# A change to a kernel

A Trainium2 kernel in raw Bass. Each change is traced through the code before it is run; then its result is given, and at the end why.

## The inputs

From the reference program:

~~~python
kernel_name = 'mk_conv_preact_d1_conv_nchw128_r2_c775bd'
_drawn_inputs = setup_inputs
def setup_inputs(seed: int=0):
    np.random.seed(seed)
    _w = jnp.asarray
    def _rec_inputs():
        import jax
        import jax.numpy as jnp
        _gk = jax.random.key(seed)
        x = -0.0002091 + 1 * jax.random.normal(jax.random.fold_in(_gk, 1), (32, 64, 56, 56), jnp.float32)
        return x
    x = _rec_inputs()
    def _L0_conv_setup():
        import jax, jax.numpy as jnp
        import numpy as np
        from jax import lax
        BN_EPS = 1e-05
        W_BITS = 8
        def quantize_weight(w, bits):
            qmax = 2.0 ** (bits - 1) - 1.0
            scale = jnp.max(jnp.abs(w)) / qmax
            wq = jnp.round(w / scale) * scale
            return w + lax.stop_gradient(wq - w)
        def conv3x3(x, w, b):
            y = lax.conv_general_dilated(x, w, window_strides=(1, 1), padding=((1, 1), (1, 1)), dimension_numbers=('NCHW', 'OIHW', 'NCHW'))
            return y + b[None, :, None, None]
        def batchnorm(x, gamma, beta):
            mu = jnp.mean(x, axis=(0, 2, 3), keepdims=True)
            var = jnp.var(x, axis=(0, 2, 3), keepdims=True)
            xhat = (x - mu) * lax.rsqrt(var + BN_EPS)
            return gamma[None, :, None, None] * xhat + beta[None, :, None, None]
        key = jax.random.key(seed)
        ks = jax.random.split(key, 5)
        N, C, H, W = (32, 64, 56, 56)
        x = jax.random.normal(ks[0], (N, C, H, W), dtype=jnp.float32)
        w1 = jax.random.normal(ks[1], (C, C, 3, 3), dtype=jnp.float32) * 0.05
        b1 = jax.random.normal(ks[2], (C,), dtype=jnp.float32) * 0.01
        w2 = jax.random.normal(ks[3], (C, C, 3, 3), dtype=jnp.float32) * 0.05
        b2 = jax.random.normal(ks[4], (C,), dtype=jnp.float32) * 0.01
        return {'x': x, 'w1': w1, 'b1': b1, 'gamma1': jnp.ones((C,), jnp.float32), 'beta1': jnp.zeros((C,), jnp.float32), 'w2': w2, 'b2': b2, 'gamma2': jnp.ones((C,), jnp.float32), 'beta2': jnp.zeros((C,), jnp.float32)}
    _L0_conv_all = _L0_conv_setup()
    _L0_conv_in = {k: v for k, v in _L0_conv_all.items() if k in ('w1', 'b1', 'gamma1', 'beta1', 'w2', 'b2', 'gamma2', 'beta2')}
    del _L0_conv_all
    return {'x': x, 'L0_conv_w1': _L0_conv_in['w1'], 'L0_conv_b1': _L0_conv_in['b1'], 'L0_conv_gamma1': _L0_conv_in['gamma1'], 'L0_conv_beta1': _L0_conv_in['beta1'], 'L0_conv_w2': _L0_conv_in['w2'], 'L0_conv_b2': _L0_conv_in['b2'], 'L0_conv_gamma2': _L0_conv_in['gamma2'], 'L0_conv_beta2': _L0_conv_in['beta2']}
def setup_inputs(seed=0):
    import zlib
    import numpy as np
    out = dict(_drawn_inputs(seed))
    spreads = {'L0_conv_gamma1': (1.0, 0.2),
     'L0_conv_beta1': (0.0, 0.1),
     'L0_conv_gamma2': (1.0, 0.2),
     'L0_conv_beta2': (0.0, 0.1)}
    factors = {}
    for name, (base, spread) in spreads.items():
        noise = np.random.default_rng([zlib.crc32(name.encode()), seed]).standard_normal(out[name].shape)
        drawn = base * np.exp(spread * noise) if base else spread * noise
        out[name] = jnp.asarray(drawn.astype(out[name].dtype))
    for name, factor in factors.items():
        out[name] = (out[name] * factor).astype(out[name].dtype)
    return out
~~~

## The kernel

This version passes the check below. Parts that the changes do not touch are left out, as marked.

~~~python
from contextlib import ExitStack
import concourse.bass as bass
from concourse import mybir
F32 = mybir.dt.float32
F16 = mybir.dt.float16
BF16 = mybir.dt.bfloat16
U32 = mybir.dt.uint32
ALU = mybir.AluOpType
ACT = mybir.ActivationFunctionType
AX = mybir.AxisListType
P = 128
GN_EPS = 1e-5
BN_EPS = 1e-5
QMAX = 127.0
ROUND = 12582912.0
GN_SCALE = 512.0
GN_GAIN = GN_SCALE * 2.0 ** 0.5
BN_SCALE = 64.0
def conv_block_kernel(nc, x, w1, b1, g1, be1, w2, b2, g2, be2, out):
    NIMG, C, H, W = x.shape
    assert C == 64 and H == 56 and W == 56 and NIMG == 32
    NP = NIMG // 2
    PIX = H * W
    J = H // 2
    KB = J + 1
    AREA = 2 * KB * W
    RB = 7
    CH = RB * W
    NQ = J // RB
    NT = C * 9
    RES = 13
    SPILL = NP - RES
    LEAD = 2
    NJ = 2
    NPC = 5
    BUF = (0, 1, 2, 1)
    GN_CHUNK = 8 * W
    NGN = PIX // GN_CHUNK
    PAIR2 = [*range(SPILL, NP), *range(SPILL)]
    SLOT2 = [t + SPILL if t < RES - SPILL else t - (RES - SPILL) for t in range(NP)]
    PAIR3 = [*PAIR2[SPILL:2 * SPILL], PAIR2[NP - 1], *PAIR2[2 * SPILL:NP - 1], *PAIR2[:SPILL]]
    SLOT3 = [*SLOT2[SPILL:2 * SPILL], None, *SLOT2[2 * SPILL:NP - 1], *SLOT2[SPILL:2 * SPILL]]
    FREE = SLOT2[NP - 1]
    IN_PSUM = SPILL
    CUTS = [[0, CH, 2 * CH, 4 * CH, 6 * CH, PIX], [0, 4 * CH, PIX]] + [[0, PIX]] * (NP - 2)
    PARTS = [NQ + 1 if u == IN_PSUM else len(CUTS[u]) - 1 for u in range(NP)]
    FIRST = [sum(PARTS[:u]) for u in range(NP + 1)]
    XPARTS = [PARTS[u - 4] if 4 <= u < 6 else 1 for u in range(NP)]
    XCOUNT = [16 * sum(XPARTS[u % 4:u + 1:4]) for u in range(NP)]
    ACT_MADE = [*((t, j) for t in range(3) for j in range(1, 4)), (4, None)]
    SUMMED = [(4, 0), (4, 2), (4, 3)] + [(t, q) for t in range(5, 13) for q in (1, 0, 2, 3)] + [(13, 0), (13, 2), (14, 0), (14, 2), (15, 0)]
    BN_PLAN = {4: [(0, 0)], 5: [(0, 1), (0, 2)], 6: [(0, 3), (1, 0)], 7: [(1, 1), (1, 2)], 8: [(1, 3), (2, 0)],
               9: [(2, 1), (2, 2)], 10: [(2, 3), (3, 0)], 11: [(3, 1), (3, 2)], 12: [(3, 3)],
               14: [(4, 1), (13, 1), (13, 3), (14, 1)], 15: [(14, 3), (15, 1), (15, 2), (15, 3)]}
    BN_ORDER = [[r for t in sorted(BN_PLAN) for r in BN_PLAN[t]], [(t, q) for t in range(NP) for q in range(NQ)]]
    BN_GROUPS = ((16, 23, 24), (16, 32, 48, 60, 63, 64))
    assert sorted([*SUMMED, *BN_ORDER[0]]) == BN_ORDER[1]
    SPILL_AT = (6, 8, 10)
    LOAD_BEHIND = {0: (5,), 1: (6,), 2: (7, 8), 3: (9, 10), 4: (11,), 5: (12,)}
    with ExitStack() as ctx:
        def sb(name, shape, dt):
            return ctx.enter_context(nc.sbuf_tensor(name, shape, dt))
        def psum(name, shape, dt):
            return ctx.enter_context(nc.psum_tensor(name, shape, dt))
        def sem(name):
            return ctx.enter_context(nc.semaphore(name))
        y1_spill = nc.dram_tensor("y1_spill", [SPILL, P, AREA], F32, kind="Internal").ap()
        y2_spill = nc.dram_tensor("y2_spill", [SPILL, P, PIX], F32, kind="Internal").ap()
        slots = sb("slots", [P, RES, AREA], F32)
# ... lines 70 to 72 left out
        def part(n):
            nonlocal used
            used += n
            assert used <= AREA
            return xa[:, used - n:used]
# ... lines 78 to 93 left out
        wmat = [sb(f"wmat{n}", [P, 9, C], BF16) for n in (1, 2)]
        bn_avg = sb("bn_avg", [P, P], F32)
# ... lines 96 to 110 left out
        gn_b_all = sb("gn_b_all", [P, NP], F32)
        skip_s = sb("skip_s", [P, NP], F32)
        skip_b = sb("skip_b", [P, NP], F32)
        bn_tup = sb("bn_tup", [P, 4 * 2 * NQ, 6], F32)
        bn_mv = sb("bn_mv", [P, 2], F32)
        bn_acc = [sb(f"bn_acc{n}", [P, 2], F32) for n in (1, 2)]
        bn_w = sb("bn_w", [P, 2, 12], F32)
        bn_affine = sb("bn_affine", [P, 2, 2], F32)
        bn_sd = sb("bn_sd", [P, 2], F32)
        conv_ps = psum("conv_ps", [P, 3, 2, 512], F32)
        stat_ps = psum("stat_ps", [P, 512], F32)
        wt_ps = psum("wt_ps", [P, 2 * 512], BF16)
        weights_loaded = [sem(f"weights_loaded{n}") for n in (1, 2)]
        params_loaded = sem("params_loaded")
        consts_set = sem("consts_set")
        eye_made = sem("eye_made")
        ident_made = sem("ident_made")
        averages_made = sem("averages_made")
        setup_chain = sem("setup_chain")
        params_spread = sem("params_spread")
        params_ready = sem("params_ready")
# ... lines 132 to 155 left out
        round_done = [sem(f"round_done{n}") for n in (1, 2)]
# ... lines 157 to 162 left out
        bn_sums = [sem(f"bn_sums{n}") for n in (1, 2)]
        bn_combined = [sem(f"bn_combined{n}") for n in (1, 2)]
# ... lines 165 to 167 left out
        bn_coef_ready = [sem(f"bn_coef_ready{n}") for n in (1, 2)]
        halo_done = sem("halo_done")
        y1_spilled = [sem(f"y1_spilled{n}") for n in range(SPILL)]
        y1_loaded = [sem(f"y1_loaded{n}") for n in range(SPILL)]
        y2_spilled = [sem(f"y2_spilled{n}") for n in range(SPILL)]
        y2_loaded = [sem(f"y2_loaded{n}") for n in range(SPILL)]
        skip_coef = sem("skip_coef")
        x3_loaded = [sem(f"x3_loaded{b}") for b in range(4)]
        u_ready = sem("u_ready")
        sum_ready = sem("sum_ready")
        last_affine = sem("last_affine")
        out_ready = sem("out_ready")
        first_stored = [sem(f"first_stored{n}") for n in range(SPILL + 1)]
        out_stored = sem("out_stored")
        A1, B1, A2 = bn_w[:, 0, 8:9], bn_w[:, 0, 9:10], bn_w[:, 1, 8:9]
        def pair_view(t, i):
            return t[2 * i:2 * i + 2].rearrange("n c h w -> (n c) (h w)")
        def piece(ap, ph, j):
            flat = lambda a: a.rearrange("p s r w -> p s (r w)")
            if ph == 0:
# ... lines 188 to 192 left out
            return [flat(v[:, :, first:stop])]
        def whole(ap, ph):
            return ap[:, 0:PIX] if ph == 0 else ap
        def slot_of(ph, t):
            return slots[:, (t % RES) if ph == 0 else SLOT2[t]]
        def hi_of(t):
            return split[:, t % 2, 0]
        def lo_of(t):
            return split[:, t % 2, 1]
        def round_rows(slot, ph, q):
            if ph == 0:
                v = slot.rearrange("p (s m) -> p s m", s=2)[:, :, W:]
            else:
                v = slot[:, 0:PIX].rearrange("p (s m) -> p s m", s=2)
            return v[:, :, q * CH:(q + 1) * CH]
        x3_buffers = [slots[:, FREE, 0:PIX], *(
            split[:, k].rearrange("p h a -> p (h a)").bitcast(F32)[:, 0:PIX] for k in range(2)), xa[:, 0:PIX]]
        spread_ps = stat_ps[:, 0:C]
        params_ps = stat_ps[:, C:C + 6]
        combined_ps = stat_ps[:, CH + 8:CH + 10]
        def bank_of(ph, t, q, a):
            if (ph, t, q) == (1, NP - 1, NQ - 1):
                return (stat_ps[:, :], wt_ps[:, :].bitcast(F32))[a]
            return conv_ps[:, BUF[q], a]
        def part_of(ap, u, k):
            if u != IN_PSUM:
                return ap[:, CUTS[u][k]:CUTS[u][k + 1]]
            halves = ap.rearrange("p (s m) -> p s m", s=2)
            if k < NQ - 1:
                return halves[:, :, k * CH:(k + 1) * CH]
            return halves[:, k - (NQ - 1), (NQ - 1) * CH:NQ * CH]
        def sums_of(u, k):
            if u != IN_PSUM:
                return part_of(slots[:, SLOT3[u], 0:PIX], u, k)
            if k < NQ - 1:
                return conv_ps[:, BUF[k], :, 0:CH]
            return bank_of(1, NP - 1, NQ - 1, k - (NQ - 1))[:, 0:CH]
        block = ctx.enter_context(nc.Block())
        @block.sync
        def _(sp):
            for n in range(NGN):
                cols = slice(n * GN_CHUNK, (n + 1) * GN_CHUNK)
                sp.dma_start(slots[:, 0, cols], pair_view(x, 0)[:, cols]).then_inc(x0_loaded[n], 16)
            def load_in_quarters(t):
                n = PIX // 4
                for k in range(4):
                    sp.dma_start(slots[:, t, k * n:(k + 1) * n], pair_view(x, t)[:, k * n:(k + 1) * n]).then_inc(x_loaded[t], 16)
            for t in range(1, 4):
                load_in_quarters(t)
            sp.wait_ge(round_done[0], 1)
            load_in_quarters(4)
            for t in range(NP):
# ... lines 245 to 255 left out
                if t in SPILL_AT:
                    n = SPILL_AT.index(t)
                    sp.wait_ge(bn_seen[0], BN_ORDER[0].index((n, NQ - 1)) + 1)
                    sp.dma_start(y1_spill[n], slots[:, n]).then_inc(y1_spilled[n], 16)
                if t - 1 in SPILL_AT:
                    n = SPILL_AT.index(t - 1)
                    sp.wait_ge(y1_spilled[n], 16)
                    sp.dma_start(slots[:, n, 0:PIX], pair_view(x, RES + n)).then_inc(x_loaded[RES + n], 16)
            for t in range(SPILL):
                sp.wait_ge(evacuated[1], NQ * (t + 1))
                sp.dma_start(y2_spill[t], slots[:, SLOT2[t], 0:PIX]).then_inc(y2_spilled[t], 16)
            for t in range(SPILL):
                sp.wait_ge(evacuated[1], NQ * (t + SPILL + 1))
                sp.wait_ge(bn_seen[1], NQ * (t + 1))
                sp.wait_ge(y2_spilled[t], 16)
                sp.dma_start(slots[:, SLOT2[NP - SPILL + t]], y1_spill[t]).then_inc(y1_loaded[t], 16)
            sp.wait_ge(evacuated[1], NQ * (2 * SPILL + 1))
            sp.wait_ge(lo_ready[1], NQ)
            sp.dma_start(x3_buffers[3], pair_view(x, PAIR3[3])).then_inc(x3_loaded[3], 16)
            sp.wait_ge(lo_ready[1], NQ * NP)
            sp.dma_start(x3_buffers[0], pair_view(x, PAIR3[0])).then_inc(x3_loaded[0], 16)
            sp.wait_ge(round_done[1], NQ * (NP - 1))
            sp.dma_start(x3_buffers[1], pair_view(x, PAIR3[1])).then_inc(x3_loaded[1], 16)
            sp.wait_ge(round_done[1], NQ * NP)
            sp.dma_start(x3_buffers[2], pair_view(x, PAIR3[2])).then_inc(x3_loaded[2], 16)
            for u in range(NP):
                dst = pair_view(out, PAIR3[u])
                src = x3_buffers[3] if u == IN_PSUM else slots[:, SLOT3[u], 0:PIX]
                for k in range(PARTS[u]):
                    sp.wait_ge(out_ready, FIRST[u] + k + 1)
                    sp.dma_start(part_of(dst, u, k), part_of(src, u, k)).then_inc(first_stored[u] if u <= SPILL else out_stored, 16)
                    if u < 2:
                        sp.dma_start(part_of(x3_buffers[u], u, k), part_of(pair_view(x, PAIR3[u + 4]), u, k)).then_inc(x3_loaded[u], 16)
                if 1 <= u <= SPILL:
                    n = u - 1
                    sp.wait_ge(first_stored[n], 16 * PARTS[n])
                    sp.dma_start(slots[:, SLOT3[n], 0:PIX], y2_spill[n]).then_inc(y2_loaded[n], 16)
            sp.wait_ge(out_stored, 16 * (NP - 1 - SPILL))
        @block.gpsimd
        def _(pool):
            def evacuation_scale(n):
                pool.wait_ge(qscale_ready, n + 1)
                nc.gpsimd.tensor_scalar(evac_scale[:, n:n + 1], qscale[:, n:n + 1],
                                        1.0 / (GN_SCALE, BN_SCALE)[n], None, ALU.mult).then_inc(evac_scale_ready, 1)
                pool.wait_ge(evac_scale_ready, n + 1)
            nc.gpsimd.memset(identf, 0.0).then_inc(consts_set, 1)
            pool.wait_ge(consts_set, 1)
            nc.gpsimd.memset(ones, 1.0).then_inc(consts_set, 1)
            nc.gpsimd.memset(wmat[1][:, :, :], 0.0).then_inc(consts_set, 1)
            nc.gpsimd.memset(neg_half, -0.5).then_inc(consts_set, 1)
            nc.gpsimd.memset(bn_avg[:, :], 0.0).then_inc(consts_set, 1)
            nc.gpsimd.memset(neg_round, -ROUND).then_inc(consts_set, 1)
            nc.gpsimd.memset(pos_round, ROUND).then_inc(consts_set, 1)
            pool.wait_ge(consts_set, 7)
            evacuation_scale(0)
            pool.wait_ge(eye_made, 1)
            for a in range(4):
                rows = slice(32 * a, 32 * a + 32)
                for h in range(2):
                    cols = slice(C * h + 32 * (a % 2), C * h + 32 * (a % 2) + 32)
                    nc.gpsimd.tensor_scalar(bn_avg[rows, cols], eye[rows, :], 0.5 / (NP * NQ), None,
                                            ALU.mult).then_inc(averages_made, 1)
                    pool.wait_ge(averages_made, 2 * a + h + 1)
            STEPS = 7
            for t in range(NJ, NP):
                m = t % 2
                base = STEPS * (t - NJ)
                tmp = lambda c: gn_tmp[:, m, c:c + 1]
                pool.wait_ge(gn_swapped, t + 1)
                nc.gpsimd.tensor_tensor(tmp(0), gn_mv[:, m, 0:1], gn_swap[:, m, 0:1], ALU.subtract).then_inc(gn_pool, 1)
                nc.gpsimd.tensor_tensor(gn_sum[:, m, :], gn_mv[:, m, :], gn_swap[:, m, :], ALU.add).then_inc(gn_pool, 1)
                pool.wait_ge(gn_pool, base + 1)
                nc.gpsimd.tensor_scalar(tmp(1), tmp(0), tmp(0), 0.5, ALU.mult, ALU.mult).then_inc(gn_pool, 1)
                pool.wait_ge(gn_pool, base + 3)
                nc.gpsimd.tensor_scalar(tmp(2), gn_sum[:, m, 1:2], tmp(1), 2 * GN_EPS, ALU.add, ALU.add).then_inc(gn_pool, 1)
                pool.wait_ge(gn_pool, base + 4)
                nc.gpsimd.tensor_tensor(tmp(3), tmp(2), neg_half, ALU.pow).then_inc(gn_pool, 1)
                pool.wait_ge(gn_pool, base + 5)
                nc.gpsimd.tensor_scalar(tmp(4), tmp(3), tmp(3), tmp(2), ALU.mult, ALU.mult).then_inc(gn_pool, 1)
                pool.wait_ge(gn_pool, base + 6)
                nc.gpsimd.tensor_scalar(tmp(5), tmp(4), -0.5 * GN_GAIN, 1.5 * GN_GAIN, ALU.mult, ALU.add).then_inc(gn_pool, 1)
                pool.wait_ge(gn_pool, base + 7)
                nc.gpsimd.tensor_tensor(gn_s_all[:, t:t + 1], tmp(5), tmp(3), ALU.mult).then_inc(gn_scale_ready, 1)
                pool.wait_ge(gn_scale_ready, t - NJ + 1)
                nc.gpsimd.tensor_scalar(gn_b_all[:, t:t + 1], gn_s_all[:, t:t + 1], gn_sum[:, m, 0:1], -0.5, ALU.mult,
                                        ALU.mult).then_inc(gn_coef_ready, 1)
            evacuation_scale(1)
        @block.scalar
        def _(sc):
            sc.dma_start(wraw[0], w1.rearrange("o i a b -> o (i a b)")).then_inc(weights_loaded[0], 16)
            for r, v in enumerate((b1, g1, be1, b2, g2, be2)):
                sc.dma_start(par_rows[r:r + 1].rearrange("r (h c) -> r h c", h=2),
                             v.rearrange("(r c) -> r c", r=1).unsqueeze(1).to_broadcast([1, 2, C])).then_inc(params_loaded, 16)
            sc.dma_start(wraw[1], w2.rearrange("o i a b -> o (i a b)")).then_inc(weights_loaded[1], 16)
            def affine(ph, t):
                if ph == 0:
                    return ACT.Identity, gn_b_all[:, t:t + 1], gn_s_all[:, t:t + 1]
                return ACT.Relu, B1, A1
            def wait_source(ph, t):
                if ph == 0:
                    sc.wait_ge(gn_coef_ready, t + 1)
                elif t >= NP - SPILL:
                    sc.wait_ge(y1_loaded[t - (NP - SPILL)], 16)
                else:
                    sc.wait_ge(halo_done, 32 * (PAIR2[t] + 1))
            def hi_whole(ph, t):
                func, bias, scale = affine(ph, t)
                wait_source(ph, t)
                nc.scalar.activation(whole(hi_of(t), ph), whole(slot_of(ph, t), ph), func, bias=bias,
                                     scale=scale).then_inc(hi_ready[ph], NQ)
            def hi_piece(ph, t, j):
                func, bias, scale = affine(ph, t)
                if j == 0:
                    wait_source(ph, t)
                for h, a in zip(piece(hi_of(t), ph, j), piece(slot_of(ph, t), ph, j)):
                    ins = nc.scalar.activation(h, a, func, bias=bias, scale=scale)
                ins.then_inc(hi_ready[ph], 1)
            def hi_and_act(t, j):
                hi_piece(0, t, j)
                func, bias, scale = affine(0, t)
                for a in piece(slot_of(0, t), 0, j):
                    ins = nc.scalar.activation(a, a, func, bias=bias, scale=scale)
                ins.then_inc(act_ready, 1)
            def act_whole(t):
                func, bias, scale = affine(0, t)
                a = whole(slot_of(0, t), 0)
                nc.scalar.activation(a, a, func, bias=bias, scale=scale).then_inc(act_ready, 1)
            def evacuate(ph, t, q):
                sc.wait_ge(round_done[ph], NQ * t + q + 1)
                if ph == 1 and q == 0 and t < 2:
                    if t == 0:
                        sc.wait_ge(hi_ready[1], NQ)
                        sc.wait_ge(direct_act[1], NQ)
                    else:
                        sc.wait_ge(lo_ready[1], 2 * NQ)
                dst = round_rows(slot_of(ph, t), ph, q)
                src, bias, scale = conv_ps[:, BUF[q], :, 0:CH], par[:, 3 * ph:3 * ph + 1], evac_scale[:, ph:ph + 1]
                total = None
                if ph == 0 and (t, q) in SUMMED:
                    n = SUMMED.index((t, q))
                    total = ysums[:, 0, n:n + 1]
                if (ph, t, q) == (0, NP - 1, NQ - 1):
                    nc.scalar.activation(dst[:, 1], src[:, 1], ACT.Identity, bias=bias, scale=scale).then_inc(half_taken, 1)
                    sc.wait_ge(half_seen, 1)
                    dst, src = dst[:, 0], src[:, 0]
                nc.scalar.activation(dst, src, ACT.Identity, bias=bias, scale=scale, accum_out=total).then_inc(evacuated[ph], 1)
            def sum_squares(t, q):
                if (t, q) in SUMMED:
                    n = SUMMED.index((t, q))
                    if n >= 2:
                        sc.wait_ge(squared, n - 1)
                    nc.scalar.activation(squares[n % 2], conv_ps[:, BUF[q], :, 0:CH], ACT.Square, bias=par[:, 0:1],
                                         scale=evac_scale[:, 0:1], accum_out=ysums[:, 1, n:n + 1]).then_inc(squared, 1)
            def weight_round(n):
                sc.wait_ge(inverse_ready, n + 1)
                nc.scalar.activation(wraw[n], wraw[n], ACT.Identity, bias=pos_round,
                                     scale=wstat[0:C, n + 2:n + 3]).then_inc(rounded, 1)
            def weight_quantise(n, first, stop):
                if first == 0:
                    sc.wait_ge(rounded, n + 1)
                nc.scalar.activation(wq[n][:, first:stop], wraw[n].rearrange("o (i t) -> o t i", t=9)[:, first:stop], ACT.Identity,
                                     bias=neg_round).then_inc(quantised, 1)
            def gn_sqrt(t):
                sc.wait_ge(gn_var_ready, t + 1)
                nc.scalar.activation(gn_sd[:, :], gn_tmp[:, t % 2, 2:3], ACT.Sqrt).then_inc(gn_sd_ready, 1)
# ... lines 421 to 483 left out
            def bn_sqrt(ph):
                sc.wait_ge(bn_var_ready[ph], 1)
                nc.scalar.activation(bn_sd[:, ph:ph + 1], bn_w[:, ph, 3:4], ACT.Sqrt, scale=-1.0).then_inc(bn_sd_ready[ph], 1)
            bn_sqrt(0)
            sc.wait_ge(bn_coef_ready[0], 1)
            sc.wait_ge(evac_scale_ready, 2)
            for j in range(4):
                hi_piece(1, 0, j)
# ... lines 492 to 496 left out
            evacuate(1, 0, 2)
            hi_piece(1, 1, 3)
            for t in range(1, NP):
                evacuate(1, t - 1, 3)
                if t + 1 < NP:
                    hi_whole(1, t + 1)
                    for q in range(3):
                        evacuate(1, t, q)
            bn_sqrt(1)
            sc.wait_ge(skip_coef, 3)
            for u in range(NP):
                if u >= 6:
                    if u - 4 == IN_PSUM:
                        sc.wait_ge(first_stored[IN_PSUM], 16 * PARTS[IN_PSUM])
                    else:
                        sc.wait_ge(out_ready, FIRST[u - 3])
                    sc.dma_start(x3_buffers[u % 4], pair_view(x, PAIR3[u])).then_inc(x3_loaded[u % 4], 16)
                if u >= NP - SPILL:
                    sc.wait_ge(y2_loaded[u - (NP - SPILL)], 16)
                bias, scale = skip_b[:, PAIR3[u]:PAIR3[u] + 1], A2
                if u == IN_PSUM:
                    sc.wait_ge(last_affine, 1)
                    bias, scale = bn_w[:, 1, 11:12], bn_w[:, 1, 10:11]
                for k in range(PARTS[u]):
                    y = sums_of(u, k)
                    nc.scalar.activation(y, y, ACT.Identity, bias=bias, scale=scale).then_inc(u_ready, 1)
        @block.vector
        def _(dve):
            def chain(semaphore):
                n = 0
                def step(ins):
                    nonlocal n
                    n += 1
                    ins.then_inc(semaphore, 1)
                    dve.wait_ge(semaphore, n)
                return step
# ... lines 533 to 545 left out
            def weight_absmax(n):
                dve.wait_ge(weights_loaded[n], 16)
                setup_step(nc.vector.tensor_reduce(wabs[0:C, n:n + 1], wraw[n], AX.X, ALU.max, apply_absolute_value=True))
                dve.wait_ge(consts_set, 7)
                nc.vector.tensor_scalar(wabsb, ones[0:C, :], wabs[0:C, n:n + 1], None, ALU.mult).then_inc(absmax_ready, 1)
            def weight_scale(n):
                dve.wait_ge(absmax_spread, n + 1)
                setup_step(nc.vector.tensor_reduce(wstat[:, n:n + 1], spread_ps, AX.X, ALU.max))
                nc.vector.tensor_scalar(qscale[:, n:n + 1], wstat[:, n:n + 1], 1.0 / QMAX, None, ALU.mult).then_inc(qscale_ready, 1)
                dve.wait_ge(qscale_ready, n + 1)
                nc.vector.reciprocal(wstat[:, n + 2:n + 3], qscale[:, n:n + 1]).then_inc(inverse_ready, 1)
# ... lines 557 to 568 left out
            def conv1_matrix():
                dve.wait_ge(transposed, 1)
                nc.vector.tensor_copy(wmat[0][:, :, :].rearrange("p t o -> p (t o)"), wt_ps[:, 0:NT]).then_inc(wmat_ready, 1)
            def conv2_matrix():
                dve.wait_ge(transposed, 2)
                nc.vector.tensor_scalar(wmat[1][:, :, :].rearrange("p t o -> p (t o)"), wt_ps[:, 0:NT], pow2[:, 0:1], None,
                                        ALU.mult).then_inc(wmat_ready, 1)
            def gn_stats(t, first=0, stop=NGN):
                m = t % 2
                if first == 0:
# ... lines 579 to 588 left out
            def gn_aggregate(t):
                m = t % 2
                dve.wait_ge(gn_tuples, t + 1)
                if t >= 2:
                    dve.wait_ge(gn_coef_ready, t - 1)
                nc.vector.bn_aggr(gn_mv[:, m, :], gn_tup[:, m].rearrange("p a b -> p (a b)")).then_inc(gn_aggregated, 1)
                dve.wait_ge(gn_aggregated, t + 1)
                nc.vector.stream_shuffle(gn_swap[:, m, :], gn_mv[:, m, :], [n ^ 1 for n in range(32)]).then_inc(gn_swapped, 1)
# ... lines 597 to 615 left out
            def apart(ph, t, j):
                return (t < 2 and j == 0) if ph == 0 else t == 0
            def area_of(ph, t, j):
                if apart(ph, t, j):
                    return slots[:, RES - 1] if ph == 0 else xa
                return slot_of(ph, t)
# ... lines 622 to 646 left out
            def act_and_lo(ph, t, j=None):
                act(ph, t, j)
                lo(ph, t, j)
            bn_steps = [chain(s) for s in bn_step]
            taken = [0, 0]
            def bn_stats(ph, *rounds):
                for t, q in rounds:
                    n = taken[ph]
                    assert BN_ORDER[ph][n] == (t, q)
                    g = sum(n >= stop for stop in BN_GROUPS[ph])
                    first = BN_GROUPS[ph][g - 1] if g else 0
                    if n == first and g:
                        dve.wait_ge(bn_sums[ph], g)
                    last = (ph, t, q) == (0, NP - 1, NQ - 1)
                    raw = last or (ph, t) == (1, NP - 1)
                    if raw:
                        dve.wait_ge(round_done[ph], NQ * t + q + 1)
                        dve.wait_ge(evac_scale_ready, ph + 1)
                        rows = [bank_of(ph, t, q, s)[:, 0:CH] for s in range(2)]
                    else:
                        dve.wait_ge(evacuated[ph], NQ * t + q + 1)
                        rows = [round_rows(slot_of(ph, t), ph, q)[:, s] for s in range(2)]
                    for s in range(2):
                        if last and s == 1:
                            ins.then_inc(half_seen, 1)
                            dve.wait_ge(half_taken, 1)
                        ins = nc.vector.bn_stats(bn_tup[:, 2 * (n - first) + s, :], rows[s])
                    ins.then_inc(bn_seen[ph], 1)
                    taken[ph] += 1
                    if n + 1 == BN_GROUPS[ph][g]:
                        bn_accumulate(ph, first, n + 1, raw)
# ... lines 678 to 694 left out
            def bn_add_summed():
                step = bn_steps[0]
                dve.wait_ge(evacuated[0], NQ * (NP - 1) + 1)
                dve.wait_ge(squared, len(SUMMED))
                step(nc.vector.tensor_reduce(ytotal, ysums, AX.X, ALU.add))
                step(nc.vector.scalar_tensor_tensor(out=bn_acc[0][:, :], in0=ytotal, scalar=0.5 / CH, in1=bn_acc[0][:, :],
                                                    op0=ALU.mult, op1=ALU.add))
            def bn_coefficients(ph):
                step = chain(bn_chain[ph])
                v = lambda c: bn_w[:, ph, c:c + 1]
                mean, neg_mean, neg_var, root = v(0), v(4), v(3), v(5)
                half_gamma, beta = bn_affine[:, ph, 0:1], bn_affine[:, ph, 1:2]
                dve.wait_ge(bn_combined[ph], 1)
                step(nc.vector.tensor_copy(bn_w[:, ph, 0:2], combined_ps))
                step(nc.vector.scalar_tensor_tensor(out=v(2), in0=mean, scalar=mean, in1=v(1), op0=ALU.mult, op1=ALU.subtract))
                nc.vector.tensor_scalar(neg_var, v(2), 0.0, BN_EPS, ALU.min, ALU.subtract).then_inc(bn_var_ready[ph], 1)
                step(nc.vector.tensor_scalar(neg_mean, mean, -1.0, None, ALU.mult))
                dve.wait_ge(bn_sd_ready[ph], 1)
                step(nc.vector.reciprocal(root, bn_sd[:, ph:ph + 1]))
                nc.vector.tensor_tensor(v(7), root, half_gamma, ALU.mult)
                step(nc.vector.scalar_tensor_tensor(out=v(6), in0=root, scalar=root, in1=neg_var, op0=ALU.mult, op1=ALU.mult))
                step(nc.vector.scalar_tensor_tensor(out=v(8), in0=v(6), scalar=3.0, in1=v(7), op0=ALU.add, op1=ALU.mult))
                shift = nc.vector.scalar_tensor_tensor(out=v(9), in0=v(8), scalar=neg_mean, in1=beta, op0=ALU.mult, op1=ALU.add)
                if ph == 0:
                    shift.then_inc(bn_coef_ready[0], 1)
                else:
                    nc.vector.tensor_scalar(v(10), v(8), evac_scale[:, 1:2], None, ALU.mult)
                    step(shift)
                    nc.vector.tensor_scalar(skip_b[:, :], gn_b_all[:, :], v(9), None, ALU.add).then_inc(skip_coef, 1)
                    dve.wait_ge(skip_coef, 3)
                    i = PAIR3[IN_PSUM]
                    nc.vector.tensor_scalar(v(11), v(8), par[:, 3:4], skip_b[:, i:i + 1], ALU.mult, ALU.add).then_inc(last_affine, 1)
            def skip_coefficients():
                nc.vector.tensor_scalar(skip_s[:, :], gn_s_all[:, :], 1.0 / GN_SCALE, None, ALU.mult).then_inc(skip_coef, 1)
                nc.vector.tensor_scalar(gn_b_all[:, :], gn_b_all[:, :], 1.0 / GN_SCALE, None, ALU.mult).then_inc(skip_coef, 1)
                dve.wait_ge(skip_coef, 2)
# ... lines 731 to 821 left out
            for t in range(1, NP):
                bn_stats(1, (t - 1, 3))
                if t == 1:
                    skip_coefficients()
                if t + 1 < NP:
                    act_and_lo(1, t + 1)
                bn_stats(1, (t, 0), (t, 1), (t, 2))
            bn_stats(1, (NP - 1, 3))
            bn_coefficients(1)
            for u in range(NP):
                i = PAIR3[u]
                dve.wait_ge(x3_loaded[u % 4], XCOUNT[u])
                for k in range(PARTS[u]):
                    xs, y = part_of(x3_buffers[u % 4], u, k), sums_of(u, k)
                    dst = xs if u == IN_PSUM else y
                    dve.wait_ge(u_ready, FIRST[u] + k + 1)
                    nc.vector.scalar_tensor_tensor(out=y, in0=xs, scalar=skip_s[:, i:i + 1], in1=y, op0=ALU.mult,
                                                   op1=ALU.add).then_inc(sum_ready, 1)
                    dve.wait_ge(sum_ready, FIRST[u] + k + 1)
                    nc.vector.scalar_tensor_tensor(out=dst, in0=y, scalar=0.0, in1=xs, op0=ALU.max, op1=ALU.add).then_inc(out_ready, 1)
        @block.tensor
        def _(pe):
            def keep_warm(n, count):
                for _ in range(count):
                    nc.tensor.matmul(conv_ps[:, 0, 0, 0:CH], wmat[n][:, 0:2, :].rearrange("p t o -> p (t o)"),
                                     wmat[n][:, :, :].rearrange("p t o -> p (t o)")[:, 0:CH], start=True, stop=True)
            def spread_absmax(n):
                pe.wait_ge(absmax_ready, n + 1)
                nc.tensor.transpose(spread_ps, wabsb, identf).then_inc(absmax_spread, 1)
            def weight_transposes(n):
                for tap in range(9):
                    if tap in (0, 5):
                        pe.wait_ge(quantised, 2 * n + (1 if tap == 0 else 2))
                    for h in range(2):
                        mm = nc.tensor.transpose(wt_ps[C * h:C * h + C, tap * C:tap * C + C], wq[n][:, tap, :], identb)
                mm.then_inc(transposed, 1)
            TAPS = ((1, 1), (1, 0), (1, 2), (0, 1), (0, 0), (0, 2), (2, 1), (2, 0), (2, 2))
            def one_tile(ph, t, n, part, q, a, b, last):
# ... lines 860 to 878 left out
            hi_all, lo_all = split[:, :, 0], split[:, :, 1]
            def conv(ph, t, pieced=False, after=None):
                for q in range(NQ):
                    if q == 3 and (ph, t) == (1, NP - 1):
                        pe.wait_ge(bn_combined[0], 1)
                    elif q == 3:
                        pe.wait_ge(evacuated[ph], t * NQ + 2)
                    elif t >= 1:
                        pe.wait_ge(evacuated[ph], t * NQ + (-3, 0, -1)[q])
                    earlier = (t, 1) if q == 3 else (t - 1, (0, 3, 2)[q])
                    if ph == 0 and earlier in SUMMED:
                        pe.wait_ge(squared, SUMMED.index(earlier) + 1)
                    for part, ready in ((hi_all, hi_ready), (lo_all, lo_ready)):
                        if pieced:
                            pe.wait_ge(ready[ph], NQ * t + q + 1)
                        elif q == 0:
                            pe.wait_ge(ready[ph], t * NQ + NQ)
                        for n in range(9):
                            for a in range(2):
                                for b in range(2):
                                    mm = one_tile(ph, t, n, part, q, a, b, n == 8 and part is lo_all)
                    mm.then_inc(round_done[ph], 1)
                    if after and q in after:
                        after[q]()
            pe.wait_ge(ident_made, 1)
            pe.wait_ge(consts_set, 7)
            spread_absmax(0)
            keep_warm(1, 10)
            pe.wait_ge(qscale_ready, 1)
            pe.wait_ge(params_loaded, 6 * 16)
            nc.tensor.transpose(params_ps, par_rows[0:6], identf[0:6, 0:6]).then_inc(params_spread, 1)
            weight_transposes(0)
            keep_warm(1, 2)
            pe.wait_ge(wmat_ready, 1)
            for t in range(NPC):
                conv(0, t, True)
            for t in range(NPC, NP - 4):
                conv(0, t)
            conv(0, NP - 4, False, {2: lambda: spread_absmax(1)})
            conv(0, NP - 3)
            conv(0, NP - 2, False, {2: lambda: weight_transposes(1)})
            conv(0, NP - 1)
            def bn_combine(ph):
                pe.wait_ge(averages_made, 8)
                pe.wait_ge(bn_sums[ph], len(BN_GROUPS[ph]) - 1)
                if ph == 1:
                    pe.wait_ge(bn_seen[1], NQ * NP)
                nc.tensor.matmul(combined_ps, bn_avg[:, :], bn_acc[ph][:, :], start=True, stop=False)
                pe.wait_ge(bn_sums[ph], len(BN_GROUPS[ph]))
                nc.tensor.matmul(combined_ps, bn_avg[:, :], bn_mv[:, :], start=False, stop=True).then_inc(bn_combined[ph], 1)
            pe.wait_ge(evacuated[0], NQ * NP - 3)
            pe.wait_ge(squared, len(SUMMED))
            pe.wait_ge(wmat_ready, 2)
            keep_warm(1, 16)
            bn_combine(0)
            keep_warm(1, 18)
            pe.wait_ge(evacuated[0], NQ * NP)
            conv(1, 0, True)
            conv(1, 1, True)
            for t in range(2, NP):
                conv(1, t)
            bn_combine(1)
_INS = ['x', 'L0_conv_w1', 'L0_conv_b1', 'L0_conv_gamma1', 'L0_conv_beta1',
        'L0_conv_w2', 'L0_conv_b2', 'L0_conv_gamma2', 'L0_conv_beta2']
def kernel(**inputs):
    import numpy as _np
    import concourse.bacc as _bacc
    from concourse import mybir as _mybir
    from concourse.bass_utils import run_bass_kernel_spmd as _run
    nc = _bacc.Bacc("TRN2", target_bir_lowering=False, num_devices=1)
    arrays, args = {}, []
    for name in _INS:
        a = _np.ascontiguousarray(inputs[name])
        arrays[f"in_{name}_dram"] = a
        args.append(nc.dram_tensor(f"in_{name}_dram", a.shape, _mybir.dt.from_np(a.dtype), kind="ExternalInput").ap())
    shape = inputs["x"].shape
    args.append(nc.dram_tensor("out_0_dram", shape, _mybir.dt.float32, kind="ExternalOutput").ap())
    conv_block_kernel(nc, *args)
    r = _run(nc, [arrays], core_ids=[0])
    return r.results[0]["out_0_dram"]
~~~

## The check

Each version is built for the chip and then run in the instruction-level simulator with its race detector on. The run must end, and the outputs must be finite and agree with the reference within bounds. A version can fail by a data race, a semaphore race, a deadlock, NaN or inf, wrong values, a read of memory that it has not written, or a refusal by the build. The simulator fills memory that was never written with NaN and refuses most reads of bytes that still belong to an earlier tile. The race detector takes semaphore waits and drains, with what follows from them, as order. Queue order serves between TensorE's matmuls and transposes, except in the row-tile case below; on another engine it does not order a compute instruction's write after an earlier compute instruction's read, whatever the distance. It also counts as data races, when nothing orders them, two engines on one PSUM bank and 32-partition quadrant, reads included; two matmuls from different row tiles of one tiling mode into one bank and quadrant; and two Pool instructions in which different Q7 cores both read or both write the same 16 partitions, the cores being counted from each operand's start partition. A wait on an engine's compute instruction covers its earlier compute instructions. Most reads of SBUF or PSUM bytes last written under another tensor's name are refused, padding included.

## Change 1, to the kernel above

~~~diff
--- before.py
+++ after.py
@@ -38,14 +38,16 @@
     NGN = PIX // GN_CHUNK
     PAIR2 = [*range(SPILL, NP), *range(SPILL)]
     SLOT2 = [t + SPILL if t < RES - SPILL else t - (RES - SPILL) for t in range(NP)]
-    PAIR3 = [*PAIR2[SPILL:2 * SPILL], PAIR2[NP - 1], *PAIR2[2 * SPILL:NP - 1], *PAIR2[:SPILL]]
-    SLOT3 = [*SLOT2[SPILL:2 * SPILL], None, *SLOT2[2 * SPILL:NP - 1], *SLOT2[SPILL:2 * SPILL]]
+    IN_PSUM = 1
+    RELOAD_INTO = (0, 2, 3)
+    PAIR3 = [PAIR2[SPILL], PAIR2[NP - 1], *PAIR2[SPILL + 1:NP - 1], *PAIR2[:SPILL]]
+    SLOT3 = [SLOT2[SPILL], None, *SLOT2[SPILL + 1:NP - 1], *SLOT2[SPILL:2 * SPILL]]
     FREE = SLOT2[NP - 1]
-    IN_PSUM = SPILL
-    CUTS = [[0, CH, 2 * CH, 4 * CH, 6 * CH, PIX], [0, 4 * CH, PIX]] + [[0, PIX]] * (NP - 2)
-    PARTS = [NQ + 1 if u == IN_PSUM else len(CUTS[u]) - 1 for u in range(NP)]
+    CUTS0 = [0, CH, 2 * CH, 4 * CH, 6 * CH, PIX]
+    PARTS = [len(CUTS0) - 1] + [NQ] * (NP - 1)
     FIRST = [sum(PARTS[:u]) for u in range(NP + 1)]
-    XPARTS = [PARTS[u - 4] if 4 <= u < 6 else 1 for u in range(NP)]
+    STORE_OF = [1, 1, 2, 2] + [NQ] * (NP - 6) + [2, 1]
+    XPARTS = [PARTS[0] if u == 4 else 1 for u in range(NP)]
     XCOUNT = [16 * sum(XPARTS[u % 4:u + 1:4]) for u in range(NP)]
     ACT_MADE = [*((t, j) for t in range(3) for j in range(1, 4)), (4, None)]
     SUMMED = [(4, 0), (4, 2), (4, 3)] + [(t, q) for t in range(5, 13) for q in (1, 0, 2, 3)] + [(13, 0), (13, 2), (14, 0), (14, 2), (15, 0)]
@@ -117,9 +119,9 @@
         bn_w = sb("bn_w", [P, 2, 12], F32)
         bn_affine = sb("bn_affine", [P, 2, 2], F32)
         bn_sd = sb("bn_sd", [P, 2], F32)
-        conv_ps = psum("conv_ps", [P, 3, 2, 512], F32)
-        stat_ps = psum("stat_ps", [P, 512], F32)
-        wt_ps = psum("wt_ps", [P, 2 * 512], BF16)
+        conv_ps = psum("conv_ps", [P, NQ, 2, 512], F32)
+        stat_ps = conv_ps[:, NQ - 1, 0]
+        wt_ps = conv_ps[:, NQ - 1, 1].bitcast(BF16)
         weights_loaded = [sem(f"weights_loaded{n}") for n in (1, 2)]
         params_loaded = sem("params_loaded")
         consts_set = sem("consts_set")
@@ -174,6 +176,11 @@
         skip_coef = sem("skip_coef")
         x3_loaded = [sem(f"x3_loaded{b}") for b in range(4)]
         u_ready = sem("u_ready")
+        diag_clear = sem("diag_clear")
+        diag_ready = sem("diag_ready")
+        kept_warm = sem("kept_warm")
+        seeded = sem("seeded")
+        skip_added = sem("skip_added")
         sum_ready = sem("sum_ready")
         last_affine = sem("last_affine")
         out_ready = sem("out_ready")
@@ -212,21 +219,23 @@
         combined_ps = stat_ps[:, CH + 8:CH + 10]
         def bank_of(ph, t, q, a):
             if (ph, t, q) == (1, NP - 1, NQ - 1):
-                return (stat_ps[:, :], wt_ps[:, :].bitcast(F32))[a]
+                return conv_ps[:, NQ - 1, a]
             return conv_ps[:, BUF[q], a]
-        def part_of(ap, u, k):
-            if u != IN_PSUM:
-                return ap[:, CUTS[u][k]:CUTS[u][k + 1]]
-            halves = ap.rearrange("p (s m) -> p s m", s=2)
-            if k < NQ - 1:
-                return halves[:, :, k * CH:(k + 1) * CH]
-            return halves[:, k - (NQ - 1), (NQ - 1) * CH:NQ * CH]
-        def sums_of(u, k):
-            if u != IN_PSUM:
-                return part_of(slots[:, SLOT3[u], 0:PIX], u, k)
-            if k < NQ - 1:
-                return conv_ps[:, BUF[k], :, 0:CH]
-            return bank_of(1, NP - 1, NQ - 1, k - (NQ - 1))[:, 0:CH]
+        def part_of(ap, u, first, stop):
+            if u == 0:
+                return ap[:, CUTS0[first]:CUTS0[stop]]
+            if u == IN_PSUM:
+                return ap.rearrange("p (s m) -> p s m", s=2)[:, :, first * CH:stop * CH]
+            return ap[:, 2 * first * CH:2 * stop * CH]
+        def banked(ap, u, k):
+            if u == IN_PSUM:
+                return part_of(ap, u, k, k + 1)
+            return part_of(ap, u, k, k + 1).rearrange("p (s m) -> p s m", s=2)
+        def sums_in(k):
+            return conv_ps[:, k, :, 0:CH]
+        def out_of(u):
+            return x3_buffers[u % 4] if u == IN_PSUM else slots[:, SLOT3[u], 0:PIX]
+        skip_diag = [wmat[0][:, :, :].rearrange("p t o -> p (t o)").bitcast(F32)[:, P * n:P * n + P] for n in range(2)]
         block = ctx.enter_context(nc.Block())
         @block.sync
         def _(sp):
@@ -278,19 +287,33 @@
             sp.dma_start(x3_buffers[1], pair_view(x, PAIR3[1])).then_inc(x3_loaded[1], 16)
             sp.wait_ge(round_done[1], NQ * NP)
             sp.dma_start(x3_buffers[2], pair_view(x, PAIR3[2])).then_inc(x3_loaded[2], 16)
-            for u in range(NP):
-                dst = pair_view(out, PAIR3[u])
-                src = x3_buffers[3] if u == IN_PSUM else slots[:, SLOT3[u], 0:PIX]
-                for k in range(PARTS[u]):
-                    sp.wait_ge(out_ready, FIRST[u] + k + 1)
-                    sp.dma_start(part_of(dst, u, k), part_of(src, u, k)).then_inc(first_stored[u] if u <= SPILL else out_stored, 16)
-                    if u < 2:
-                        sp.dma_start(part_of(x3_buffers[u], u, k), part_of(pair_view(x, PAIR3[u + 4]), u, k)).then_inc(x3_loaded[u], 16)
-                if 1 <= u <= SPILL:
-                    n = u - 1
-                    sp.wait_ge(first_stored[n], 16 * PARTS[n])
-                    sp.dma_start(slots[:, SLOT3[n], 0:PIX], y2_spill[n]).then_inc(y2_loaded[n], 16)
-            sp.wait_ge(out_stored, 16 * (NP - 1 - SPILL))
+            def store(u):
+                for first in range(0, PARTS[u], STORE_OF[u]):
+                    stop = first + STORE_OF[u]
+                    sp.wait_ge(out_ready, FIRST[u] + stop)
+                    sp.dma_start(part_of(pair_view(out, PAIR3[u]), u, first, stop),
+                                 part_of(out_of(u), u, first, stop)).then_inc(first_stored[u] if u <= SPILL else out_stored, 16)
+                    if u == 0:
+                        sp.dma_start(part_of(x3_buffers[0], u, first, stop),
+                                     part_of(pair_view(x, PAIR3[4]), u, first, stop)).then_inc(x3_loaded[0], 16)
+            def wait_stored(u):
+                sp.wait_ge(first_stored[u], 16 * (PARTS[u] // STORE_OF[u]))
+            def reload_sums(n):
+                wait_stored(RELOAD_INTO[n])
+                sp.dma_start(slots[:, SLOT3[RELOAD_INTO[n]], 0:PIX], y2_spill[n]).then_inc(y2_loaded[n], 16)
+            store(0)
+            store(1)
+            reload_sums(0)
+            store(2)
+            wait_stored(IN_PSUM)
+            sp.dma_start(x3_buffers[1], pair_view(x, PAIR3[5])).then_inc(x3_loaded[1], 16)
+            store(3)
+            reload_sums(1)
+            store(4)
+            reload_sums(2)
+            for u in range(5, NP):
+                store(u)
+            sp.wait_ge(out_stored, 16 * sum(PARTS[u] // STORE_OF[u] for u in range(SPILL + 1, NP)))
         @block.gpsimd
         def _(pool):
             def evacuation_scale(n):
@@ -340,6 +363,19 @@
                 nc.gpsimd.tensor_scalar(gn_b_all[:, t:t + 1], gn_s_all[:, t:t + 1], gn_sum[:, m, 0:1], -0.5, ALU.mult,
                                         ALU.mult).then_inc(gn_coef_ready, 1)
             evacuation_scale(1)
+            pool.wait_ge(round_done[0], NQ * NP)
+            for n in range(2):
+                nc.gpsimd.memset(skip_diag[n], 0.0).then_inc(diag_clear, 1)
+            pool.wait_ge(diag_clear, 2)
+            pool.wait_ge(skip_coef, 1)
+            for u in range(1, NP):
+                if u >= 3:
+                    pool.wait_ge(skip_added, NQ * (u - 2))
+                i = PAIR3[u]
+                for h in range(2):
+                    half = slice(C * h, C * h + C)
+                    nc.gpsimd.tensor_scalar(skip_diag[u % 2][half, half], bn_avg[half, half], skip_s[half, i:i + 1],
+                                            2.0 * NP * NQ, ALU.mult, ALU.mult).then_inc(diag_ready, 1)
         @block.scalar
         def _(sc):
             sc.dma_start(wraw[0], w1.rearrange("o i a b -> o (i a b)")).then_inc(weights_loaded[0], 16)
@@ -503,23 +539,33 @@
                     for q in range(3):
                         evacuate(1, t, q)
             bn_sqrt(1)
+            def first_affine(k):
+                y = part_of(out_of(0), 0, k, k + 1)
+                nc.scalar.activation(y, y, ACT.Identity, bias=skip_b[:, PAIR3[0]:PAIR3[0] + 1], scale=A2).then_inc(u_ready, 1)
+            def seed(u, k):
+                if u == IN_PSUM:
+                    src, bias, scale = sums_in(k), bn_w[:, 1, 11:12], bn_w[:, 1, 10:11]
+                else:
+                    sc.wait_ge(out_ready, FIRST[u - 1] + k + 1)
+                    src, bias, scale = banked(out_of(u), u, k), skip_b[:, PAIR3[u]:PAIR3[u] + 1], A2
+                nc.scalar.activation(sums_in(k), src, ACT.Identity, bias=bias, scale=scale).then_inc(seeded, 1)
             sc.wait_ge(skip_coef, 3)
-            for u in range(NP):
-                if u >= 6:
-                    if u - 4 == IN_PSUM:
-                        sc.wait_ge(first_stored[IN_PSUM], 16 * PARTS[IN_PSUM])
-                    else:
-                        sc.wait_ge(out_ready, FIRST[u - 3])
-                    sc.dma_start(x3_buffers[u % 4], pair_view(x, PAIR3[u])).then_inc(x3_loaded[u % 4], 16)
+            first_affine(0)
+            first_affine(1)
+            sc.wait_ge(last_affine, 1)
+            for k in range(3):
+                seed(IN_PSUM, k)
+                first_affine(k + 2)
+            sc.wait_ge(kept_warm, 1)
+            seed(IN_PSUM, 3)
+            for u in range(2, NP):
                 if u >= NP - SPILL:
                     sc.wait_ge(y2_loaded[u - (NP - SPILL)], 16)
-                bias, scale = skip_b[:, PAIR3[u]:PAIR3[u] + 1], A2
-                if u == IN_PSUM:
-                    sc.wait_ge(last_affine, 1)
-                    bias, scale = bn_w[:, 1, 11:12], bn_w[:, 1, 10:11]
-                for k in range(PARTS[u]):
-                    y = sums_of(u, k)
-                    nc.scalar.activation(y, y, ACT.Identity, bias=bias, scale=scale).then_inc(u_ready, 1)
+                for k in range(NQ):
+                    if k == NQ - 1 and 6 <= u + 3 < NP:
+                        sc.wait_ge(out_ready, FIRST[u])
+                        sc.dma_start(x3_buffers[(u + 3) % 4], pair_view(x, PAIR3[u + 3])).then_inc(x3_loaded[(u + 3) % 4], 16)
+                    seed(u, k)
         @block.vector
         def _(dve):
             def chain(semaphore):
@@ -828,17 +874,21 @@
                 bn_stats(1, (t, 0), (t, 1), (t, 2))
             bn_stats(1, (NP - 1, 3))
             bn_coefficients(1)
-            for u in range(NP):
-                i = PAIR3[u]
+            dve.wait_ge(x3_loaded[0], XCOUNT[0])
+            for k in range(PARTS[0]):
+                xs, y = part_of(x3_buffers[0], 0, k, k + 1), part_of(out_of(0), 0, k, k + 1)
+                dve.wait_ge(u_ready, k + 1)
+                nc.vector.scalar_tensor_tensor(out=y, in0=xs, scalar=skip_s[:, PAIR3[0]:PAIR3[0] + 1], in1=y, op0=ALU.mult,
+                                               op1=ALU.add).then_inc(sum_ready, 1)
+                dve.wait_ge(sum_ready, k + 1)
+                nc.vector.scalar_tensor_tensor(out=y, in0=y, scalar=0.0, in1=xs, op0=ALU.max, op1=ALU.add).then_inc(out_ready, 1)
+            for u in range(1, NP):
                 dve.wait_ge(x3_loaded[u % 4], XCOUNT[u])
-                for k in range(PARTS[u]):
-                    xs, y = part_of(x3_buffers[u % 4], u, k), sums_of(u, k)
-                    dst = xs if u == IN_PSUM else y
-                    dve.wait_ge(u_ready, FIRST[u] + k + 1)
-                    nc.vector.scalar_tensor_tensor(out=y, in0=xs, scalar=skip_s[:, i:i + 1], in1=y, op0=ALU.mult,
-                                                   op1=ALU.add).then_inc(sum_ready, 1)
-                    dve.wait_ge(sum_ready, FIRST[u] + k + 1)
-                    nc.vector.scalar_tensor_tensor(out=dst, in0=y, scalar=0.0, in1=xs, op0=ALU.max, op1=ALU.add).then_inc(out_ready, 1)
+                for k in range(NQ):
+                    dve.wait_ge(skip_added, NQ * (u - 1) + k + 1)
+                    nc.vector.scalar_tensor_tensor(out=banked(out_of(u), u, k), in0=sums_in(k), scalar=0.0,
+                                                   in1=banked(x3_buffers[u % 4], u, k), op0=ALU.max,
+                                                   op1=ALU.add).then_inc(out_ready, 1)
         @block.tensor
         def _(pe):
             def keep_warm(n, count):
@@ -923,9 +973,10 @@
                 pe.wait_ge(bn_sums[ph], len(BN_GROUPS[ph]) - 1)
                 if ph == 1:
                     pe.wait_ge(bn_seen[1], NQ * NP)
-                nc.tensor.matmul(combined_ps, bn_avg[:, :], bn_acc[ph][:, :], start=True, stop=False)
+                nc.tensor.matmul(combined_ps, bn_avg[:, :], bn_acc[ph][:, :], start=ph == 0, stop=False, skip_group_check=ph == 1)
                 pe.wait_ge(bn_sums[ph], len(BN_GROUPS[ph]))
-                nc.tensor.matmul(combined_ps, bn_avg[:, :], bn_mv[:, :], start=False, stop=True).then_inc(bn_combined[ph], 1)
+                nc.tensor.matmul(combined_ps, bn_avg[:, :], bn_mv[:, :], start=False, stop=True,
+                                 skip_group_check=ph == 1).then_inc(bn_combined[ph], 1)
             pe.wait_ge(evacuated[0], NQ * NP - 3)
             pe.wait_ge(squared, len(SUMMED))
             pe.wait_ge(wmat_ready, 2)
@@ -938,6 +989,22 @@
             for t in range(2, NP):
                 conv(1, t)
             bn_combine(1)
+            pe.wait_ge(bn_sums[1], len(BN_GROUPS[1]))
+            for _ in range(40):
+                mm = nc.tensor.matmul(conv_ps[:, NQ - 1, 1, CH + 8:512], wmat[1][:, 0:2, :].rearrange("p t o -> p (t o)"),
+                                      wmat[1][:, :, :].rearrange("p t o -> p (t o)")[:, 0:512 - CH - 8], start=False, stop=True,
+                                      skip_group_check=True)
+            mm.then_inc(kept_warm, 1)
+            for u in range(1, NP):
+                pe.wait_ge(diag_ready, 2 * u)
+                pe.wait_ge(x3_loaded[u % 4], XCOUNT[u])
+                for k in range(NQ):
+                    pe.wait_ge(seeded, NQ * (u - 1) + k + 1)
+                    xs = banked(x3_buffers[u % 4], u, k)
+                    for h in range(2):
+                        mm = nc.tensor.matmul(sums_in(k)[:, h], skip_diag[u % 2], xs[:, h], start=False, stop=True,
+                                              skip_group_check=True)
+                    mm.then_inc(skip_added, 1)
 _INS = ['x', 'L0_conv_w1', 'L0_conv_b1', 'L0_conv_gamma1', 'L0_conv_beta1',
         'L0_conv_w2', 'L0_conv_b2', 'L0_conv_gamma2', 'L0_conv_beta2']
 def kernel(**inputs):
~~~

### Trace

1. Hunks in order.
- H1: `IN_PSUM = 1`, `RELOAD_INTO = (0, 2, 3)`, new `PAIR3`, `SLOT3`, `PARTS`, `STORE_OF`, `XPARTS`.
- H2: `conv_ps` becomes [P, 4, 2, 512] (8 banks); `stat_ps` is bank 6, `wt_ps` bank 7, both views of it.
- H3: semaphores `diag_clear`, `diag_ready`, `kept_warm`, `seeded`, `skip_added`.
- H4: `bank_of`, `part_of`, `banked`, `sums_in`, `out_of`; `skip_diag` as fp32 views of `wmat[0]`.
- H5: SP stores, y2 reloads, x3 loads.
- H6: Pool clears and fills `skip_diag`.
- H7: ScalarE `first_affine`, `seed`, x3 loads for u+3.
- H8: VectorE final pass.
- H9: `bn_combine(1)` with `start=False`.
- H10: 40 warm matmuls into bank 7, skip matmuls into `sums_in(k)`.

2. Constants. SPILL=3, NQ=4, CH=392. PAIR3=[6,2,7,8,...,15,0,1,3,4,5]. SLOT2=[3..12,0,1,2,3,4,5]; SLOT3=[6,None,7,...,12,0,1,2,3,4,6,7,8]; FREE=5. PARTS=[5,4,...]; FIRST[u]=5+4(u-1) for u≥1. RELOAD_INTO gives slots 6,7,8, equal to SLOT3[13:16]. XCOUNT: buffer 0 16,96,112,128; buffer 1 16,32,48,64; buffers 2 and 3 likewise. Loads: u=0..3 once each, u=4 in five parts, u=5 by SP, u+3=6..15 by ScalarE. Totals agree. `out_stored`: u=4..13 one each, u=14 two, u=15 four, 16·16=256.

3. Space and shapes. PSUM was 6+1+1 banks, now 8. `wmat[0]` is 576 bf16 = 288 fp32; two 128-column views end at 256. Warm matmul: out columns 400:512, rhs 112 columns. Skip matmul: fp32 [128,128] by [128,392], one bank each.

4. Bank 6 at the end of phase 1. Pair t=15 rounds 0..2 sit in banks 0..5, round 3 in banks 6 and 7, columns 0:392; `combined_ps` is bank 6 columns 400:402. Does `start=False` add onto the phase-0 statistics? The Trainium skill, "PSUM — Partial Sum Buffer", states that a first matmul clears the bits of the whole bank on the quadrants it writes, and that a matmul without the flag overwrites where the bit is clear. Round (1,15,3) opens its groups in bank 6 after `bn_combined[0]`, so columns 400:402 lose their bits and the first combine matmul overwrites, the second adds. The flags inside `one_tile` are left out. With no new start, the bits on 0:392 stay set in all eight banks, which the seeds need: ScalarE writes leave the bits alone, and the skip matmul adds.

5. Bank conflicts on 6 and 7. The combine waits `bn_seen[1] >= 64`, after the raw `bn_stats` reads. The warm matmuls follow in PE order after `bn_sums[1] >= 6`. VectorE copies `combined_ps` after `bn_combined[1]`. `seed(1,3)` touches banks 6, 7 after `kept_warm` and after `last_affine`, which VectorE raises after that copy. Seeds k=0..2 in banks 0..5 wait `last_affine`, which follows all raw `bn_stats` reads of t=15. Those pairs are ordered. The body of `bn_accumulate` is left out.

6. Bank cycle for u≥1. seed(u,k) raises `seeded` to 4(u-1)+k+1; PE waits that value, raises `skip_added`; VectorE waits the same value, raises `out_ready` to FIRST[u]+k+1; seed(u+1,k) waits `FIRST[u]+k+1`. u=2,k=0: waits 6, the VectorE op (1,0). u=15,k=3: waits FIRST[14]+4=61, op (14,3). Each bank pair passes ScalarE, PE, VectorE in a closed ring.

7. Layout and values. For u=1 chunk k is both image halves, as the conv round wrote them; `banked` uses the same shape for xs and out. For u≥2 chunk k is 784 contiguous values split in two, the same for slot, xs and store. Result: relu(A2·y+skip_b+skip_s·x)+x, as before. `bn_avg[half, half]`: row block a, column block 64h+32(a%2); a=0,1 with h=0 give the diagonal of 0:64, a=2,3 with h=1 that of 64:128. 0.5/64 · 128 = 1, so the diagonal holds `skip_s`. Off-diagonal blocks come from the memset.

8. `skip_diag` writers. The memsets wait `round_done[0] >= 64`, after the last printed use of `wmat[0]` (`keep_warm` is only called with n=1). The bytes stay under the name `wmat1`. `skip_coef >= 1` covers `skip_s`. Overwriting at u≥3 waits `skip_added >= 4(u-2)`: u=3 waits 4, all matmuls of u=1. The write after the write of u-2 is ordered through `diag_ready` and `skip_added`. PE waits `diag_ready >= 2u`, counted on one engine in order.

9. Pool neighbours. For h=0 the operands cover partitions 0:64, for h=1 64:128; with cores counted from the start partition both use cores 0..3 on disjoint partitions, so these two do not collide. For u=1 and u=2 no wait separates the instructions: (1,0) and (2,0) both read `bn_avg[0:64]` and `skip_s[0:64]` with the same core per 16 partitions, and write different buffers. Same core, same partitions: no clash.

10. Earlier Pool accesses with another start. The memsets start at 0 and cover 128 partitions; the h=1 write to 64:128 uses cores 0..3 where the memset used 4..7. `pool.wait_ge(diag_clear, 2)` orders them. `bn_avg` rows were written from starts 0,32,64,96; `averages_made` waits up to 8 order them. The last GroupNorm instruction reads and writes partitions 0:128 and raises `gn_coef_ready`; the following `evacuation_scale(1)` ends in a wait on its own increment, which covers earlier Pool instructions. The two memsets use equal cores.

11. x3 buffer reuse. u=4 parts into buffer 0 wait `out_ready >= k+1`, after both reads of that part; the increments 16→96 are all awaited together. Could the first load (16) mix with them? They issue after `out_ready`, behind VectorE's wait for 16. u=5 into buffer 1 waits `first_stored[1] >= 64`, all four stores of u=1. ScalarE at u=3,k=3 loads buffer 2 for u=6 after `out_ready >= FIRST[3]=13`, the end of u=2, which also covers PE's reads and PE's wait on `x3_loaded[2] >= 16`. u=6 loads buffer 1 (u=9) after u=5 ends. u=12 loads u=15. PE does not wait on `x3_loaded[0]` at 16, only 96 onward.

12. Stores and reloads. `wait_stored(0)`=80, (2)=32, (3)=32 match 5, 2, 2 DMAs. Reload n lands in slots 6,7,8 after its store; ScalarE waits `y2_loaded[u-13]`; VectorE's write to that slot follows through `seeded`. The y2 spill was awaited earlier on SP. u=0 in slot 6: `first_affine` follows `skip_coef >= 3`, downstream of `evacuated` and `bn_stats`.

13. Deadlock? VectorE needs `u_ready` 5 before u=1: ScalarE issues parts 0,1, then 2,3,4 after `last_affine`, already raised. u=4 needs five x parts, issued in `store(0)`. u=5 needs SP past `store(2)` and the u=1 stores. `store(4)` needs only XCOUNT[4]. Reloads precede u=13. `kept_warm` needs only `bn_sums[1]`. No cycle forms.

14. Legality. The VectorE op has one PSUM input. ScalarE in place on fp32 PSUM is allowed. Pool touches SBUF only, with its pointer scalar on the same start partition. `skip_group_check` is a builder option; the Trainium skill does not say what it checks.

15. Forecast. No certain fault appears in the printed lines. The riskiest access is the `start=False` matmul onto ScalarE-seeded PSUM, and the combine onto old statistics; both rest on the bits left by the last conv round, and `pe.wait_ge(seeded, ...)` plus `sc.wait_ge(kept_warm, 1)` close the ordering. Wrong values from unseen flags rank next. The version should pass.

Verdict before the run: it passes the check (chance of passing: 70 in 100).

### Result

The version passed the check. It also gave the right result on a Trainium2 chip.

## Why change 1 passed

A near version failed with a data race:

~~~text
PsumBankConflict: PSUM bank conflict (core 0): Activation READ(conv_ps) and the earlier PE WRITE(conv_ps) both use PSUM bank 7, partitions 0-31, and nothing orders them: the earlier instruction is PE instruction #9537 and engine Activation is only synchronized with PE instructions through #9497.
Prior Instruction I-12164 :  PE Matmult out=[dt.float32@conv_ps_set+3984:[[4096, 128], [1, 112]]] in=[dt.bfloat16@wmat2_set:[[576, 128], [1, 112]], dt.bfloat16@wmat2_set:[[576, 128], [1, 128]]] start_tensor_calc=False stop_tensor_calc=True tile_size=(128, 128) tile_position=(0, 0) 
[cut]
~~~

From that version to this one:

~~~diff
--- before.py
+++ after.py
@@ -179,4 +179,5 @@
         diag_clear = sem("diag_clear")
         diag_ready = sem("diag_ready")
+        kept_warm = sem("kept_warm")
         seeded = sem("seeded")
         skip_added = sem("skip_added")
@@ -556,4 +557,5 @@
                 seed(IN_PSUM, k)
                 first_affine(k + 2)
+            sc.wait_ge(kept_warm, 1)
             seed(IN_PSUM, 3)
             for u in range(2, NP):
@@ -990,7 +992,8 @@
             pe.wait_ge(bn_sums[1], len(BN_GROUPS[1]))
             for _ in range(40):
-                nc.tensor.matmul(conv_ps[:, NQ - 1, 1, CH + 8:512], wmat[1][:, 0:2, :].rearrange("p t o -> p (t o)"),
-                                 wmat[1][:, :, :].rearrange("p t o -> p (t o)")[:, 0:512 - CH - 8], start=False, stop=True,
-                                 skip_group_check=True)
+                mm = nc.tensor.matmul(conv_ps[:, NQ - 1, 1, CH + 8:512], wmat[1][:, 0:2, :].rearrange("p t o -> p (t o)"),
+                                      wmat[1][:, :, :].rearrange("p t o -> p (t o)")[:, 0:512 - CH - 8], start=False, stop=True,
+                                      skip_group_check=True)
+            mm.then_inc(kept_warm, 1)
             for u in range(1, NP):
                 pe.wait_ge(diag_ready, 2 * u)
~~~

The weakest place is PSUM bank 7. The change adds 40 warm matmuls into `conv_ps[:, NQ - 1, 1, CH + 8:512]`, columns 400:512. ScalarE's `seed(IN_PSUM, 3)` reads and writes `sums_in(3)`, columns 0:392 of banks 6 and 7. The columns are disjoint. The rule, from the check and from the Trainium skill, "PSUM — Partial Sum Buffer", is that two engines on one bank and quadrant, when nothing orders them, can collide whatever the columns, with an error and wrong or dropped data.

`last_affine` orders ScalarE with TensorE only through `bn_combined[1]`, and the warm matmuls come after that increment. `mm.then_inc(kept_warm, 1)` on the last one and `sc.wait_ge(kept_warm, 1)` before the seed close the gap, since matmuls complete in program order.

The near version lacks these lines. Its message names an Activation READ and a PE WRITE of 112 columns from `wmat2` in bank 7. ScalarE was synchronized through #9497 and the write was #9537: 40 apart, the length of the warm loop. The read is likely `seed(IN_PSUM, 3)`. The kernel above had no warm matmuls there, so `last_affine` sufficed.

The values rest on written-bits: with `start=ph == 0`, no matmul clears bank 6 after the last conv round, so the skip matmuls add onto the seeds. The chip run gave the right result.

The trace in hindsight. The forecast was right. Step 5 decided it by putting `seed(1,3)` on banks 6 and 7 behind `kept_warm` and `last_affine`; step 15 named that wait, the one the near version lacks. Step 4 rested on the start flags in the left-out `one_tile`, and step 5 on the left-out `bn_accumulate`. The pass and the chip run settle the doubt about those flags: the combine overwrote columns 400:402 and the skip matmuls added onto the seeds. The check also accepted `skip_group_check`, which step 14 left open.

To carry over. When filler or warm-up matmuls are added into unused columns of a PSUM bank, check that every ScalarE or VectorE access to that bank and quadrant is ordered against them by semaphore waits or drains, with what follows from them. A wait on an earlier TensorE instruction does not cover them, and disjoint columns do not protect.
